# A change to a kernel

A Trainium2 kernel in raw Bass. Each change is traced through the code before it is run; then its result is given, and at the end why.

## The inputs

The reference program's inputs, by name, type and shape:

~~~text
x: float32 [64, 32, 256]
ctx_768: float32 [64, 257, 192]
mask_BxS2_bf1: bool [64, 257]
L0_xattn_Wq: float32 [256, 256]
L0_xattn_Wk: float32 [192, 256]
L0_xattn_Wv: float32 [192, 256]
L0_xattn_Wo: float32 [256, 256]
L0_attn_Wq: float32 [256, 256]
L0_attn_bq: float32 [256]
L0_attn_Wk: float32 [256, 256]
L0_attn_bk: float32 [256]
L0_attn_Wv: float32 [256, 256]
L0_attn_bv: float32 [256]
L0_ffn_Wr: float32 [256, 8]
L0_ffn_br: float32 [8]
L0_ffn_W1: float32 [8, 256, 1024]
L0_ffn_b1: float32 [8, 1024]
L0_ffn_W2: float32 [8, 1024, 512]
L0_ffn_b2: float32 [8, 512]
L0_ffn_W3: float32 [8, 512, 256]
L0_ffn_b3: float32 [8, 256]
~~~

## The kernel

This version passes the check below. Parts that the changes do not touch are left out, as marked.

~~~python
import math
from contextlib import ExitStack
import concourse.bass as bass
from concourse import mybir
F32 = mybir.dt.float32
F32R = mybir.dt.float32r
BF16 = mybir.dt.bfloat16
I32 = mybir.dt.int32
U8 = mybir.dt.uint8
ACT = mybir.ActivationFunctionType
ALU = mybir.AluOpType
AX = mybir.AxisListType
P = 128
EPS = 1e-5
MASKED = -1.0e30
def perceiver_kernel(nc, x, ctx_turned, last_turned, mask, Wq, Wk, Wv, Wo, lWq_turned, lbq, lWk_turned, lbk, lWv, lbv,
                     Wr, br, W1, b1, W2, b2, W3, b3, out):
    B, S, D = x.shape
    JM, C = ctx_turned.shape[2], Wk.shape[0]
    J = JM + 1
    HEADS, HD = 16, D // 16
    GROUPS = HEADS * S // P
    HG = HEADS // GROUPS
    HP = HG // 2
    BLOCK = HD + 1
    BT = P // S
    TILES = B * S // P
    C2 = C - P
    E = Wr.shape[1]
    F1, F2 = W1.shape[2], W2.shape[2]
    SLOTS = (B * S + E * (P - 1)) // P
    AHEAD = 5
    ROW = 2 * D
    N_TOKENS = B * S
    COLS1, COLS23 = D // P * F1, F1 // P * F2 + F2 // P * D
    W3_AT = F1 // P * F2
    BUFFERS1, BUFFERS23 = 3, 2
    HI, LO = 0, 1
    x_rows = x.rearrange("b s d -> (b s) d")
    out_rows = out.rearrange("b s d -> (b s) d")
    with ExitStack() as stack:
        address = {}
        def sb(name, shape, dt=F32):
            address[name] = -(-nc.sbuf_base // 32) * 32
            return stack.enter_context(nc.sbuf_tensor(name, shape, dt))
        def over(name, place, at, shape, dt=F32):
            return nc.alloc_sbuf_tensor_at(name, shape, dt, offset=address[place] + 4 * at, align_bytes=4)
        def sem(name):
            return stack.enter_context(nc.semaphore(name))
        def bank(name):
            return stack.enter_context(nc.psum_tensor(name, [P, 512], F32))
# ... lines 52 to 59 left out
        w23 = over("w23", "area", at23, [P, BUFFERS23, 2, COLS23], F32R)
        w1_raw = over("w1_raw", "area", 0, [P, BUFFERS1, 2, COLS1])[:, :, LO, :]
        w23_raw = over("w23_raw", "area", at23, [P, BUFFERS23, 2, COLS23])[:, :, LO, :]
        def place1(b, part):
            return (2 * b + part) * COLS1
        def place23(b, part):
            return at23 + (2 * b + part) * COLS23
# ... lines 67 to 91 left out
        mask_dram = nc.dram_tensor("mask_dram", (B, J), F32, kind="Internal").ap()
# ... lines 93 to 121 left out
        x3n = sb("x3n", [P, 2 * D])
        rows_dram = nc.dram_tensor("rows_dram", (N_TOKENS, ROW), F32, kind="Internal").ap()
# ... lines 124 to 131 left out
        before = sb("before", [P, P], BF16)
# ... lines 133 to 166 left out
        bias_cols = sb("bias_cols", [P, E * (F1 + F2) // P])
        slot_x = sb("slot_x", [P, AHEAD, ROW])
        ones_r = sb("ones_r", [P, P], F32R)
        y = sb("y", [P, AHEAD, D])
        h1_hi = sb("h1_hi", [P, F1 // P, P], F32R)
        b3_parts = sb("b3_parts", [P, E * D], F32R)
# ... lines 173 to 178 left out
        h1 = over("h1", "v", 0, [P, F1 // P, P])
        z2 = lqk[:, :, :].rearrange("p w s -> p (w s)")
        h1_parts = [h1_hi, sb("h1_lo", [P, F1 // P, P], F32R)]
        h2 = x3n[:, :].rearrange("p (f s) -> p f s", s=P)
        h2_parts = [over(name, place, 0, [P, F2 // P, P], F32R)[:, :, :] for name, place in (("h2_hi", "kT"), ("h2_lo", "xr"))]
        ps_z1 = [ps_p, ps_kv]
        ps_t1 = [ps_s[2], ps_s[0]]
        ps_z2, ps_t2, ps_y, ps_xT = ps_s[1], ps_s[3], ps_o, ps_m
# ... lines 187 to 204 left out
        slot_in = [sem(f"slot_in{i}") for i in range(AHEAD)]
# ... lines 206 to 211 left out
        t1_filled = sem("t1_filled")
        gelu1_done = sem("gelu1_done")
        h1_hi_done = sem("h1_hi_done")
        h1_done = sem("h1_done")
        z2_filled = sem("z2_filled")
        z2_copied = sem("z2_copied")
        t2_filled = sem("t2_filled")
        gelu2_done = sem("gelu2_done")
        h2_hi_done = sem("h2_hi_done")
        h2_done = sem("h2_done")
        y_filled = sem("y_filled")
        y_copied = sem("y_copied")
        y_done = sem("y_done")
        y_stored = [sem(f"y_stored{i}") for i in range(AHEAD)]
        w_in = sem("w_in")
        wq_in = sem("wq_in")
        k_in = sem("k_in")
        v_in = sem("v_in")
        consts = sem("consts")
        zeroed = sem("zeroed")
        wk_rounded = sem("wk_rounded")
        wk_split = sem("wk_split")
        wv_rounded = sem("wv_rounded")
# ... lines 235 to 282 left out
        out_stored = sem("out_stored")
        def alone(eng):
            eng.sem_inc(waits_ended, 1)
        def turn(T, e):
            if isinstance(T, int) and T < 2:
                return 2 * (T + 1) + {0: 0, 1: 1, 3: 2, 4: 3, 5: 4, 6: 5, 7: 6}[e]
            if isinstance(T, int) and T == TILES + 1:
                return 8 * T - 7 + {0: 0, 2: 1, 5: 2, 6: 3}[e]
            if isinstance(T, int) and T >= TILES - 1:
                return 7 * T + TILES - 6 + {0: 0, 3: 1, 2: 2, 4: 3, 5: 4, 6: 5, 7: 6}[e]
            return 8 * T - 5 + {0: 0, 1: 1, 3: 2, 2: 3, 4: 4, 5: 5, 6: 6, 7: 7}[e]
        def parts(T):
            if not isinstance(T, int):
                return True, True, True
            return T + 1 < TILES, 1 <= T <= TILES, 2 <= T <= TILES + 1
        def over_tiles(eng, iteration):
            for T in (-1, 0, 1):
                iteration(T)
            with eng.Fori(2, TILES - 2) as T:
                iteration(T)
            for T in (TILES - 2, TILES - 1, TILES, TILES + 1):
                iteration(T)
        def in_tiles(T):
            return not isinstance(T, int) or 0 <= T < TILES
        def next_rows(T):
            return 0 <= T + 2 < TILES if isinstance(T, int) else True
        def exists(T, k):
            return not isinstance(T, int) or 0 <= BT * T + k < B
        def over_slots(eng, step):
            for q in range(AHEAD):
                step(q, 0, q)
            with eng.Fori(1, SLOTS // AHEAD) as run:
                for q in range(AHEAD):
                    step(AHEAD * run + q, run, q)
            for i in range(SLOTS // AHEAD * AHEAD, SLOTS):
                step(i, i // AHEAD, i % AHEAD)
        def follows(i, n):
            return not isinstance(i, int) or i + n < SLOTS
        def turned_rows(i):
            return (xT_parts_1, xT_raw_1) if isinstance(i, int) and i == 1 else (xT_parts, xT_raw)
        def last_but_one(i):
            return follows(i, 1) and not follows(i, 2)
        def before_by(n, i, run, q):
            if isinstance(i, int) and i < n:
                return None
            return (run, q - n) if q >= n else (run - 1, q - n + AHEAD)
        def later(T, k, n):
            return T + (k + n) // BT, (k + n) % BT
        def flat3(ap):
            return ap.rearrange("p c s -> p (c s)")
        MAPPED, ROUTED = 25, 29
        PIECES = (slice(0, W3_AT // 2), slice(W3_AT // 2, W3_AT), slice(W3_AT, COLS23))
        ROUNDED_EARLY = [(0, None), (0, 0), (0, 1), (0, 2), (1, None)]
        EARLY = [(True, 0), (False, 0), (True, 1), (False, 1)]
        LATE = [(True, 2)]
# ... lines 338 to 341 left out
        def _(sp):
            def load_ctx(T, b):
                n = BT * T + b
                sp.dma_start(ctx_raw[:, b, :, :], ctx_turned[n].rearrange("(c p) j -> p c j", p=P)).then_inc(ctx_in[b], 16)
            def load_mask(T, b):
                sp.dma_start(mask_add[:, b, :], mask_dram[bass.ds(BT * T + b, 1), :].to_broadcast([P, J])).then_inc(mask_in[b], 16)
            def load_x(dst, T, s):
                sp.dma_start(dst[:, :], x_rows.rearrange("(t p) d -> t p d", p=P)[T]).then_inc(s, 16)
# ... lines 350 to 371 left out
            for i, w in enumerate((lbq, lbk)):
                sp.dma_start(lbias[:, 2 * i:2 * i + 2], w.rearrange("(c p) -> p c", p=P), allow_slow_non_contiguous=True).then_inc(w_in, 16)
            sp.dma_start(bv_rows[:, 0:D], lbv.rearrange("(o n) -> o n", o=1).to_broadcast([P, D])).then_inc(w_in, 16)
            sp.dma_start(br_rows[:, :], br.rearrange("(o n) -> o n", o=1).to_broadcast([P, E])).then_inc(w_in, 16)
# ... lines 376 to 389 left out
            ahead(1)
            sp.dma_start(bias_rows[0:E * F1 // P, :], b1.rearrange("e (c p) -> (e c) p", p=P)).then_inc(bias_in, 16)
            sp.dma_start(bias_rows[E * F1 // P:, :], b2.rearrange("e (c p) -> (e c) p", p=P)).then_inc(bias_in, 16)
            for row in (0, 32):
# ... lines 394 to 402 left out
            def load_first(e):
                sp.dma_start(w1_raw[:, e % BUFFERS1, :].rearrange("p (k n) -> p k n", n=F1),
                             W1[e].rearrange("(k p) n -> p k n", p=P)).then_inc(w1_in[e % BUFFERS1], 16)
            def load_other(e, piece):
                b, w, n = e % BUFFERS23, W2 if piece < 2 else W3, F2 if piece < 2 else D
                rows_of = slice(piece * F1 // 2, (piece + 1) * F1 // 2) if piece < 2 else slice(0, F2)
                sp.dma_start(w23_raw[:, b, PIECES[piece]].rearrange("p (k n) -> p k n", n=n),
                             w[e][rows_of, :].rearrange("(k p) n -> p k n", p=P)).then_inc(w23_in[b][piece], 16)
# ... lines 411 to 436 left out
        def _(pool):
# ... lines 438 to 457 left out
            def prepare_band():
                n = 6
                for base, mult, pattern in ((2, 1, [[-1, P]]), (2, -1, [[1, P]]),
                                            (0, 1, [[-S, BT], [0, S]]), (S - 1, -1, [[S, BT], [0, S]])):
                    view = band[:, :] if len(pattern) == 1 else band[:, :].rearrange("p (a b) -> p a b", b=S)
                    g.affine_select(out=view, in_=view, compare_op=ALU.is_ge, fill=MASKED, base=base,
                                    pattern=pattern, channel_multiplier=mult).then_inc(zeroed, 1)
                    n += 1
                    pool.wait_ge(zeroed, n)
# ... lines 467 to 485 left out
            def shift_ctx(T, b):
                n = BT * T + b
                pool.wait_ge(ctx_in[b], 16 * (T + 1))
                if isinstance(T, int) and T == 0 and b == 0:
                    pool.wait_ge(last_in, 16)
                g.tensor_tensor(ctx_raw[:, b, :, :], ctx_raw[:, b, :, :],
                                last_ctxT[:, :, bass.ds(n, 1)].to_broadcast([P, 2, JM]), ALU.subtract).then_inc(shifted, 1)
            def split_ctx(T, b):
                n = BT * T + b
                pool.wait_ge(split_hi, n + 1)
                g.tensor_tensor(ctx_parts[:, b % 2, 2:4, :], ctx_raw[:, b, :, :],
                                ctx_parts[:, b % 2, 0:2, :].bitcast(F32), ALU.subtract).then_inc(split_done, 1)
            def place_queries(b):
                g.tensor_tensor(qd[:, b, :, :].rearrange("p c (h s) -> p c h s", h=HP),
                                q[:, :, b * S:(b + 1) * S].unsqueeze(2).to_broadcast([P, 2, HP, S]),
                                head_mask[:, :].unsqueeze(1).unsqueeze(3).to_broadcast([P, 2, HP, S]), ALU.mult).then_inc(qd_done, 1)
            def keep_last_prob(n, k):
                pool.wait_ge(exp_done, GROUPS * (n + 1))
                pool.wait_ge(o_done, n - 1 if not (isinstance(n, int) and n < 2) else 0)
                alone(pool)
                g.tensor_copy(last_prob[:, k % 2, :], prob[:, :, JM:J].rearrange("p g o -> p (g o)")).then_inc(last_prob_kept, 1)
            def scale_of(i, t):
                pool.wait_ge(ln_moments[i], t + 1)
                alone(pool)
                g.tensor_scalar(var_eps[i][:, :], moments[i][:, 1:2], EPS, None, ALU.add).then_inc(ln_eps[i], 1)
                pool.wait_ge(ln_eps[i], t + 1)
                g.tensor_tensor(rstd[i][:, :], var_eps[i][:, :], neg_half[:, :], ALU.pow).then_inc(ln_rstd[i], 1)
            def iteration(T):
# ... lines 514 to 527 left out
                for k in range(BT):
                    n = BT * T + k
                    if k == 3 and has_out:
                        pool.wait_ge(m_emptied, turn(T, 6) + 1)
                        alone(pool)
                        g.tensor_scalar(band_shifted[:, :], band[:, :], lv[:, D:D + 1], None, ALU.add).then_inc(band_done, 1)
                    if in_tiles(T):
                        keep_last_prob(n, k)
# ... lines 536 to 552 left out
                if isinstance(T, int) and T == 1:
                    g.memset(b3_parts[:, :].bitcast(F32), 0.0).then_inc(b3_zeroed, 1)
                    g.memset(ones_r[:, :].bitcast(F32), 1.0).then_inc(b3_zeroed, 1)
                if isinstance(T, int) and T == TILES - 1:
                    pool.wait_ge(b3_zeroed, 2)
                    pool.wait_ge(b3_in, 32)
                    pool.wait_ge(last_prob_kept, B)
                    for row in (0, 32):
                        g.tensor_copy(b3_parts[row:row + 1, :], b3_raw[row:row + 1, :]).then_inc(b3_rounded, 1)
                    pool.wait_ge(b3_rounded, 2)
                    g.tensor_tensor(b3_parts[32:33, :], b3_raw[32:33, :], b3_parts[32:33, :].bitcast(F32), ALU.subtract).then_inc(b3_split, 1)
                    pool.wait_ge(b3_split, 1)
                if isinstance(T, int) and T == 0:
# ... lines 566 to 569 left out
            def gather_slot(i):
                q = i % AHEAD
                if i >= AHEAD:
                    pool.wait_ge(y_done, i - AHEAD + 1)
                    pool.wait_ge(y_stored[q], 16 * (i // AHEAD))
                g.indirect_dma_start(out=slot_x[:, q, :], out_offset=None, in_=rows_dram,
                                     in_offset=bass.IndirectOffsetOnAxis(ap=slot_ids[:, i, 0:1], axis=0),
                                     bounds_check=last_row, oob_is_err=False).then_inc(slot_in[q], 16)
            def lo_xT(i):
                pool.wait_ge(xT_hi_done, i + 1)
                pool.wait_ge(xT_copied, i + 1)
                places, raw = turned_rows(i)
                g.tensor_tensor(flat3(places[LO]), flat3(raw[:, :, :]), flat3(places[HI]).bitcast(F32),
                                ALU.subtract).then_inc(xT_done, 1)
            def lo_h1(i):
                for half in range(2):
                    fs = slice(half * F1 // P // 2, (half + 1) * F1 // P // 2)
                    pool.wait_ge(h1_hi_done, 2 * i + half + 1)
                    g.tensor_tensor(h1_parts[LO][:, fs, :], h1[:, fs, :], h1_parts[HI][:, fs, :].bitcast(F32), ALU.subtract).then_inc(h1_done, 1)
            def lo_h2(i):
                pool.wait_ge(h2_hi_done, i + 1)
                g.tensor_tensor(h2_parts[LO], h2, h2_parts[HI].bitcast(F32), ALU.subtract).then_inc(h2_done, 1)
            def add_residual(i):
                q = i % AHEAD
                pool.wait_ge(slot_in[q], 16 * (i // AHEAD + 1))
                pool.wait_ge(y_copied, i + 1)
                g.tensor_tensor(y[:, q, :], y[:, q, :], slot_x[:, q, 0:D], ALU.add).then_inc(y_done, 1)
            def scatter_slot(i):
                q = i % AHEAD
                pool.wait_ge(y_done, i + 1)
                g.indirect_dma_start(out=out_rows, out_offset=bass.IndirectOffsetOnAxis(ap=slot_ids[:, i, 1:2], axis=0),
                                     in_=y[:, q, :], in_offset=None, bounds_check=last_row, oob_is_err=False).then_inc(y_stored[q], 16)
            pool.reg_mov(last_row, N_TOKENS - 1)
            pool.wait_ge(rows_done, 16 * TILES)
            pool.wait_ge(route, MAPPED)
            gather_slot(0)
            gather_slot(1)
            pool.wait_ge(route, ROUTED)
            lo_xT(0)
# ... lines 609 to 611 left out
            for i in range(SLOTS):
                if i > 0:
                    add_residual(i - 1)
                if i + 3 < SLOTS:
                    gather_slot(i + 3)
                if i > 0:
                    scatter_slot(i - 1)
                if i + 2 < SLOTS:
                    lo_xT(i + 2)
                if not last_but_one(i):
                    lo_h2(i)
                if i + 1 < SLOTS:
                    lo_h1(i + 1)
                if last_but_one(i):
                    lo_h2(i)
            add_residual(SLOTS - 1)
            scatter_slot(SLOTS - 1)
        @block.scalar
        def _(act):
            a = nc.scalar
            def round_ctx(T, b):
                n = BT * T + b
                act.wait_ge(shifted, n + 1)
                if not (isinstance(T, int) and T == 0 and b < 2):
                    act.wait_ge(v_filled, n - 1)
                a.copy(ctx_parts[:, b % 2, 0:2, :], ctx_raw[:, b, :, :]).then_inc(split_hi, 1)
            def exponentials(n, k):
                for g in range(GROUPS):
                    act.wait_ge(s_masked, GROUPS * n + g + 1)
                    a.activation(prob[:, g, :], prob[:, g, :], ACT.Exp, bias=neg_max[:, g:g + 1], scale=-1.0).then_inc(exp_done, 1)
            def copy_k(n):
                act.wait_ge(k_filled, n + 1)
                a.copy(kT[:, :, 0:JM], ps_kv[:, :].rearrange("p (c j) -> p c j", c=2)).then_inc(k_copied, 1)
            def copy_v(n, k):
                act.wait_ge(v_filled, n + 1)
                a.copy(v[:, k % 2, :, :, 0:HD], ps_kv[:, :].rearrange("p (t h e) -> p t h e", t=2, h=HEADS)).then_inc(v_copied, 1)
            def copy_probT(n):
                act.wait_ge(p_filled, 2 * n + 2)
                a.copy(probT[:, 1, :], ps_p[:, :]).then_inc(p_copied[1], 1)
            def copy_q(T):
                act.wait_ge(m_filled, turn(T, 1) + 1)
                if not (isinstance(T, int) and T < 0):
                    act.wait_ge(qd_done, BT * (T + 1))
                a.copy(q[:, :, :].rearrange("p c s -> p (c s)"), ps_m[:, 0:2 * P]).then_inc(m_emptied, 1)
            def local_exponentials(T):
                act.wait_ge(m_emptied, turn(T, 0))
                a.activation(lprob[:, :], lprob[:, :], ACT.Exp, bias=lneg_max[:, 0:1], scale=-1.0,
                             accum_out=lrow_sum[:, 0:1]).then_inc(lexp_done, 1)
            def keep_x2(T):
                act.wait_ge(xn2_done, T)
                act.wait_ge(m_emptied, turn(T, 4))
                alone(act)
                a.copy(x2_kept[:, :], x2[:, :]).then_inc(x2_kept_done, 1)
            def keep_rows(T):
                act.wait_ge(xn3_done, T - 1)
                act.dma_start(rows_dram.rearrange("(t p) d -> t p d", p=P)[T - 2], x3n[:, :]).then_inc(rows_done, 16)
            def iteration(T):
                has_q, has_out, has_local = parts(T)
                if isinstance(T, int) and T < 0:
# ... lines 671 to 676 left out
                    act.wait_ge(k_in, 16 * 3)
                    a.copy(wkv_hi[:, 0, :, :], wkv[:, 0, :, :]).then_inc(wk_rounded, 1)
                    round_ctx(0, 0)
                    copy_q(T)
                    act.wait_ge(v_in, 16 * 3)
                    a.copy(wkv_hi[:, 1, :, :], wkv[:, 1, :, :]).then_inc(wv_rounded, 1)
                    copy_k(0)
                    round_ctx(0, 1)
# ... lines 685 to 708 left out
            def copy_xT(i):
                act.wait_ge(xT_filled, i + 1)
                places, raw = turned_rows(i)
                a.copy(flat3(places[HI]), ps_xT[:, 0:D]).then_inc(xT_hi_done, 1)
                a.copy(flat3(raw[:, :, :]), ps_xT[:, 0:D]).then_inc(xT_copied, 1)
            def copy_z1(i):
                for half in range(2):
                    act.wait_ge(z1_filled, 2 * i + half + 1)
                    a.copy(z1[:, half * F1 // 2:(half + 1) * F1 // 2], ps_z1[half][:, :]).then_inc(z1_copied, 1)
            def copy_y(i, q):
                act.wait_ge(y_filled, i + 1)
                alone(act)
                a.copy(y[:, q, :], ps_y[:, 0:D]).then_inc(y_copied, 1)
            def copy_z2(i):
                act.wait_ge(z2_filled, i + 1)
                a.copy(z2, ps_z2[:, :]).then_inc(z2_copied, 1)
            def first_layer(i, e):
                for half in range(2):
                    act.wait_ge(t1_filled, 2 * i + half + 1)
                    alone(act)
                    for c in range(4):
                        f = 4 * half + c
                        last = a.activation(h1[:, f, :], ps_t1[half][:, c * P:(c + 1) * P], ACT.Gelu,
                                            bias=bias_cols[:, bass.ds(e * (F1 // P) + f, 1)])
                    last.then_inc(gelu1_done, 1)
                    act.wait_ge(gelu1_done, 2 * i + half + 1)
                    a.copy(h1_parts[HI][:, 4 * half:4 * half + 4, :], h1[:, 4 * half:4 * half + 4, :]).then_inc(h1_hi_done, 1)
            def second_layer(i, e):
                act.wait_ge(t2_filled, i + 1)
                alone(act)
                for c in range(F2 // P):
                    last = a.activation(h2[:, c, :], ps_t2[:, c * P:(c + 1) * P], ACT.Gelu,
                                        bias=bias_cols[:, bass.ds(e * (F2 // P) + E * F1 // P + c, 1)])
                last.then_inc(gelu2_done, 1)
                act.wait_ge(gelu2_done, i + 1)
                a.copy(h2_parts[HI], h2).then_inc(h2_hi_done, 1)
            def expert_of(i):
                return act.value_load(slot_expert_int[0:1, bass.ds(i, 1)], min_val=0, max_val=E - 1)
            act.wait_ge(route, 1)
            for e, piece in ROUNDED_EARLY:
                if piece is None:
                    act.wait_ge(w1_in[e], 16)
                    a.copy(w1[:, e, HI, :], w1_raw[:, e, :]).then_inc(early_rounded, 1)
                else:
                    act.wait_ge(w23_in[e][piece], 16)
                    a.copy(w23[:, e, HI, PIECES[piece]], w23_raw[:, e, PIECES[piece]]).then_inc(early_rounded, 1)
            act.wait_ge(bias_turned, 1)
            a.copy(bias_cols[:, :], ps_s[3][:, 0:E * (F1 + F2) // P]).then_inc(bias_done, 1)
            act.wait_ge(bias_done, 1)
            a.activation(row_inv[:, 0:1], neg_half[:, :], ACT.Gelu, bias=neg_half[:, 0:1])
            act.wait_ge(route, ROUTED)
            copy_xT(0)
            copy_xT(1)
            copy_z1(0)
            first_layer(0, expert_of(0))
            copy_z1(1)
            def slot(i, run, q):
                copy_z2(i)
                if not follows(i, 1):
                    copy_y(i - 1, q - 1)
                if follows(i, 2):
                    copy_xT(i + 2)
                if not last_but_one(i):
                    second_layer(i, expert_of(i))
                if follows(i, 1):
                    first_layer(i + 1, expert_of(i + 1))
                if last_but_one(i):
                    second_layer(i, expert_of(i))
                if follows(i, 2):
                    copy_z1(i + 2)
                if not last_but_one(i):
                    copy_y(i, q)
            over_slots(act, slot)
        @block.vector
        def _(dve):
            d = nc.vector
            def f32(ap):
                return ap.bitcast(F32)
            def last_rows():
                dve.wait_ge(last_step, 1)
                d.tensor_copy(last_vT[:, :, :], ps_o[:, 0:2 * B].rearrange("p (c b) -> p c b", c=2)).then_inc(last_copied, 1)
            def moments_of(i, t, src):
                d.bn_stats(stats[i][:, :], src).then_inc(ln_stats[i], 1)
                dve.wait_ge(ln_stats[i], t + 1)
                alone(dve)
                d.bn_aggr(moments[i][:, :], stats[i][:, :]).then_inc(ln_moments[i], 1)
            def normalise(i, t, src, dst, done):
                dve.wait_ge(ln_rstd[i], t + 1)
                d.tensor_scalar(dst, src, moments[i][:, 0:1], rstd[i][:, 0:1], ALU.subtract, ALU.mult).then_inc(done, 1)
            def mask_scores(T, n, k, groups):
                dve.wait_ge(s_filled, n + 1)
                dve.wait_ge(mask_in[k], 16 * (T + 1))
                dve.wait_ge(last_prob_kept, n)
                alone(dve)
                for r in groups:
                    d.tensor_tensor_reduce(prob[:, r, :], ps_s[r][:, 0:J], mask_add[:, k, :], -(HD ** -0.5), 3.0e38,
                                           ALU.add, ALU.min, neg_max[:, r:r + 1]).then_inc(s_masked, 1)
            def finish_batch(T, k):
                n = BT * T + k
# ... lines 808 to 811 left out
                d.tensor_tensor(row_sum[:, :], weighed[:, :, HD:BLOCK].rearrange("p g o -> p (g o)"),
                                last_prob[:, k % 2, :], ALU.add).then_inc(sum_done, 1)
                dve.wait_ge(sum_done, n + 1)
                d.reciprocal(row_inv[:, :], row_sum[:, :]).then_inc(inv_done, 1)
# ... lines 816 to 820 left out
            def copy_probT(n):
                dve.wait_ge(p_filled, 2 * n + 1)
                d.tensor_copy(probT[:, 0, :], ps_p[:, :]).then_inc(p_copied[0], 1)
            def middle(T, k):
# ... lines 825 to 832 left out
                if k == 1 and has_local:
# ... lines 834 to 840 left out
                        d.scalar_tensor_tensor(out=x3, in0=ps_m[:, 2 * P:4 * P], scalar=lrow_inv[:, 0:1], in1=x2_kept[:, :],
                                               op0=ALU.mult, op1=ALU.add).then_inc(m_emptied, 1)
                if k == 3 and (has_out or has_local):
                    dve.wait_ge(m_filled, turn(T, 6) + 1)
# ... lines 845 to 850 left out
            def fuse_local_weights(k):
                if k == 2:
                    dve.wait_ge(fused_filled, 1)
                    d.tensor_copy(lw_qk[:, :, :], ps_m[:, :].rearrange("p (c n) -> p c n", c=2)).then_inc(fused_copied, 1)
                else:
                    dve.wait_ge(fused_filled, 2)
                    d.tensor_copy(lq_bias[:, :], ps_m[:, 0:2]).then_inc(fused_copied, 1)
                    d.tensor_copy(lw_v[:, :, D:D + 1].rearrange("p c o -> p (c o)"), ps_m[:, 2:4]).then_inc(fused_copied, 1)
                    d.tensor_copy(bv_rows[:, D:D + 1], ps_m[:, 4:5]).then_inc(fused_copied, 1)
            def add_input(T):
                t = T - 1
                dve.wait_ge(m_filled, turn(T, 3) + 1)
                dve.wait_ge(xr_in, 16 * (t + 1))
                if not (isinstance(T, int) and T < 2):
                    dve.wait_ge(x2_kept_done, t)
                d.tensor_tensor(x2[:, :], ps_m[:, 0:D], xr[:, :], ALU.add).then_inc(m_emptied, 1)
                dve.wait_ge(m_emptied, turn(T, 3) + 1)
                moments_of(1, t, x2[:, :])
# ... lines 869 to 900 left out
            def split_first_rows(i, done):
                d.tensor_tensor(wkv_lo[:, i, 0, :], wkv[:, i, 0, :], f32(wkv_hi[:, i, 0, :]), ALU.subtract).then_inc(done, 1)
            def split_last_rows(i, done):
                d.tensor_tensor(wkv_hi[C2:P, i, 1, :], wkv[C2:P, i, 1, :], f32(wkv_hi[C2:P, i, 1, :]), ALU.subtract).then_inc(done, 1)
# ... lines 905 to 963 left out
            def then(ins):
                steps[0] += 1
                ins.then_inc(route, 1)
                dve.wait_ge(route, steps[0])
            def by_tile(ap):
                return ap.rearrange("p e t -> p t e")
            def over_experts(ap):
                return ap.unsqueeze(1).to_broadcast([P, E, TILES])
            def over_all_tiles(ap):
                return ap.unsqueeze(2).to_broadcast([P, E, TILES])
# ... lines 974 to 1027 left out
            for first_matrix, e in EARLY + LATE:
# ... lines 1029 to 1032 left out
                for n, (piece_in, columns) in enumerate(pieces):
# ... lines 1034 to 1037 left out
                    if early:
                        dve.wait_ge(early_rounded, ROUNDED_EARLY.index((e, None if first_matrix else n)) + 1)
                    for at in range(columns.start, columns.stop, 512):
                        part = slice(at, at + 512)
                        if not early:
                            d.tensor_copy(w[:, b, HI, part], raw[:, b, part]).then_inc(rounded, 1)
                            k += 1
                            dve.wait_ge(rounded, k)
                        last = d.tensor_tensor(w[:, b, LO, part], raw[:, b, part], f32(w[:, b, HI, part]), ALU.subtract)
                        if at + 512 == columns.stop:
                            last.then_inc(ready, 1)
                        elif early:
                            last.then_inc(rounded, 1)
                            k += 1
                            dve.wait_ge(rounded, k)
        @block.tensor
        def _(pe):
            t = nc.tensor
            chunks = lambda hi, lo: ((0, hi, 0), (1, hi, 1), (2, hi, 0), (3, hi, 1), (0, lo, 0))
            def keys(n, buffer):
                pe.wait_ge(split_done, n + 1)
                pe.wait_ge(v_copied, n)
                for half in range(2):
                    for i, (c, w, r) in enumerate(chunks(wkv_hi, wkv_lo)):
                        last = t.matmul(ps_kv[:, half * JM:(half + 1) * JM], w[:, 0, r, half * P:(half + 1) * P], ctx_parts[:, buffer, c, :],
                                        start=(i == 0), stop=(i == 4))
                last.then_inc(k_filled, 1)
            def values(n, buffer):
                pe.wait_ge(k_copied, n + 1)
                for jt in range(2):
                    for i, (c, w, r) in enumerate(chunks(wkv_hi, wkv_lo)):
                        last = t.matmul(ps_kv[:, jt * D:(jt + 1) * D], ctx_parts[:, buffer, c, jt * P:(jt + 1) * P], w[:, 1, r, :],
                                        start=(i == 0), stop=(i == 4))
                last.then_inc(v_filled, 1)
            def scores(n, k):
                pe.wait_ge(k_copied, n + 1)
                pe.wait_ge(qd_done, n + 1)
                pe.wait_ge(s_masked, GROUPS * n)
                for half in range(2):
                    for r in range(GROUPS):
                        rows = slice(r * 2 * HD, (r + 1) * 2 * HD)
                        last = t.matmul(ps_s[r][half * HP * S:(half + 1) * HP * S, 0:J], qd[rows, k, half, :], kT[rows, half, 0:J],
                                        start=True, stop=True)
                last.then_inc(s_filled, 1)
# ... lines 1082 to 1095 left out
            def transpose_probs(n, jt):
                if jt == 0:
                    pe.wait_ge(p_copied[1], n)
                else:
                    pe.wait_ge(p_copied[0], n + 1)
                for g in range(GROUPS):
                    if jt == 0:
                        pe.wait_ge(exp_done, GROUPS * n + g + 1)
                    last = t.transpose(ps_p[:, g * P:(g + 1) * P], prob[:, g, jt * P:(jt + 1) * P], ident[:, :])
                last.then_inc(p_filled, 1)
            def keep_clock(n):
                for _ in range(n):
                    t.transpose(ps_s[0][:, 0:P], ident[:, :], ident[:, :])
            def my_turn(T, e):
                pe.wait_ge(m_emptied, turn(T, e))
# ... lines 1111 to 1135 left out
            def turn_next_rows(T):
                _, _, has_local = parts(T)
                my_turn(T, 0)
                if isinstance(T, int) and T == 1:
                    pe.wait_ge(fused_copied, 4)
                pe.wait_ge(xn1_done, T + 2)
                for c in range(2):
                    last = t.transpose(ps_m[:, c * P:(c + 1) * P], xn1[:, c * P:(c + 1) * P], ident[:, :])
                if not has_local:
                    last.then_inc(m_filled, 1)
            def queries(T):
                if isinstance(T, int) and T < 0:
                    pe.wait_ge(wq_in, 16)
                my_turn(T, 1)
                for half in range(2):
                    for c in range(2):
                        last = t.matmul(ps_m[:, half * P:(half + 1) * P], wq[:, c, half * P:(half + 1) * P],
                                        turned0[:, c * P:(c + 1) * P], start=(c == 0), stop=(c == 1))
                last.then_inc(m_filled, 1)
            def router_logits(T):
                _, has_out, _ = parts(T)
                my_turn(T, 6)
                for c in range(2):
                    last = t.matmul(ps_m[:, D + E:D + 2 * E], turned4[:, (2 + c) * P:(3 + c) * P], wr[:, c, :], start=(c == 0), stop=(c == 1))
                if not has_out:
                    last.then_inc(m_filled, 1)
# ... lines 1162 to 1207 left out
            def last_rows():
                pe.wait_ge(last_in, 16)
                for half in range(2):
                    for c, rows_c in ((0, P), (1, C2)):
                        last = t.matmul(ps_o[:, half * B:(half + 1) * B], wkv[0:rows_c, 1, c, half * P:(half + 1) * P],
                                        last_ctxT[0:rows_c, c, :], start=(c == 0), stop=(c == 1))
                last.then_inc(last_step, 1)
# ... lines 1215 to 1276 left out
            t.matmul(ps_m[:, 0:n_et], before[:, :], chosen_flat, start=True, stop=True)
            t.matmul(ps_m[:, n_et:2 * n_et], ones_bf[:, :], chosen_flat, start=True, stop=True).then_inc(chosen_counted, 1)
            t.transpose(ps_s[3][:, 0:n_b], bias_rows[:, :], ident[0:n_b, 0:n_b]).then_inc(bias_turned, 1)
            for T in range(TILES):
# ... lines 1281 to 1285 left out
            PRODUCTS = ((HI, HI), (HI, LO), (LO, HI))
            def weight(w, buffer, part, at, n):
                return w[:, bass.ds(buffer, 1), part, at:at + n].rearrange("p o n -> p (o n)")
            def turn_x(i, run, q):
                pe.wait_ge(slot_in[q], 16 * (run + 1))
                pe.wait_ge(xT_copied, i)
                for c in range(2):
                    last = t.transpose(ps_xT[:, c * P:(c + 1) * P], slot_x[:, q, D + c * P:D + (c + 1) * P], ident[:, :])
                last.then_inc(xT_filled, 1)
            def layer1_half(i, e, half, products):
                places, _ = turned_rows(i)
                for xp, wp in products:
                    if half == 0 and xp == LO:
                        pe.wait_ge(xT_done, i + 1)
                    for c in range(2):
                        last = t.matmul(ps_z1[half][:, :], places[xp][:, c, :], weight(w1, e % BUFFERS1, wp, c * F1 + half * 512, 512),
                                        start=(xp == HI and wp == HI and c == 0), stop=(xp == LO and c == 1))
                if products[-1][0] == LO:
                    last.then_inc(z1_filled, 1)
            def layer1(i, e, between=None):
                pe.wait_ge(w1_ready, e + 1)
                pe.wait_ge(xT_hi_done, i + 1)
                for half in range(2):
                    pe.wait_ge(z1_copied, 2 * i - 1 + half if follows_first(i) else 0)
                    layer1_half(i, e, half, PRODUCTS)
                    if between is not None and half == 0:
                        between()
            def first_layer1(e):
                pe.wait_ge(w1_ready, e + 1)
                pe.wait_ge(xT_hi_done, 1)
                for half in range(2):
                    layer1_half(0, e, half, PRODUCTS[0:2])
                turn_x(1, 0, 1)
                for half in range(2):
                    layer1_half(0, e, half, PRODUCTS[2:3])
            def follows_first(i):
                return not isinstance(i, int) or i > 0
            def turn_z1_half(i, half):
                pe.wait_ge(z1_copied, 2 * i + half + 1)
                pe.wait_ge(h1_hi_done, 2 * i)
                for c in range(4):
                    f = 4 * half + c
                    last = t.transpose(ps_t1[half][:, c * P:(c + 1) * P], z1[:, f * P:(f + 1) * P], ident[:, :])
                last.then_inc(t1_filled, 1)
            def turn_z1(i):
                for half in range(2):
                    turn_z1_half(i, half)
            def layer2(i, e):
                pe.wait_ge(z2_copied, i)
                for products in (PRODUCTS[0:2], PRODUCTS[2:3]):
                    for half in range(2):
                        pe.wait_ge(w23_ready, 3 * e + half + 1)
                        for hp, wp in products:
                            for f in range(4 * half, 4 * half + 4):
                                if wp == HI and f == 4 * half:
                                    pe.wait_ge(h1_done if hp == LO else h1_hi_done, 2 * i + half + 1)
                                last = t.matmul(ps_z2[:, :], h1_parts[hp][:, f, :], weight(w23, e % BUFFERS23, wp, f * F2, F2),
                                                start=(hp == HI and wp == HI and f == 0), stop=(hp == LO and f == F1 // P - 1))
                last.then_inc(z2_filled, 1)
            def turn_z2(i):
                pe.wait_ge(z2_copied, i + 1)
                pe.wait_ge(h2_hi_done, i)
                for c in range(F2 // P):
                    last = t.transpose(ps_t2[:, c * P:(c + 1) * P], z2[:, c * P:(c + 1) * P], ident[:, :])
                last.then_inc(t2_filled, 1)
            def layer3(i, e):
                pe.wait_ge(w23_ready, 3 * e + 3)
                pe.wait_ge(h2_hi_done, i + 1)
                pe.wait_ge(y_copied, i)
                t.matmul(ps_y[:, 0:D], ones_r[:, :], b3_parts[:, bass.ds(e * D, D)], start=True, stop=False)
                for hp, wp in PRODUCTS:
                    if hp == LO:
                        pe.wait_ge(h2_done, i + 1)
                    for c in range(F2 // P):
                        last = t.matmul(ps_y[:, 0:D], h2_parts[hp][:, c, :], weight(w23, e % BUFFERS23, wp, W3_AT + c * D, D),
                                        start=False, stop=(hp == LO and c == F2 // P - 1))
                last.then_inc(y_filled, 1)
            def expert_of(i):
                return pe.value_load(slot_expert_int[0:1, bass.ds(i, 1)], min_val=0, max_val=E - 1)
            pe.wait_ge(b3_split, 1)
            pe.wait_ge(b3_zeroed, 2)
            pe.wait_ge(route, ROUTED)
            experts = [expert_of(i) for i in range(2)]
            turn_x(0, 0, 0)
            first_layer1(experts[0])
            turn_z1_half(0, 0)
            layer1(1, experts[1], between=lambda: turn_z1_half(0, 1))
            def slot(i, run, q):
                expert = expert_of(i)
                layer2(i, expert)
                if postponed:
                    layer3(i - 1, postponed.pop())
                if follows(i, 2):
                    ahead = expert_of(i + 2)
                    turn_x(i + 2, run + (q + 2) // AHEAD, (q + 2) % AHEAD)
                if follows(i, 1):
                    turn_z1(i + 1)
                turn_z2(i)
                if follows(i, 2):
                    layer1(i + 2, ahead)
                if last_but_one(i):
                    postponed.append(expert)
                else:
                    layer3(i, expert)
            postponed = []
            over_slots(pe, slot)
_INS = ['x', 'ctx_turned', 'ctx_last', 'mask_BxS2_bf1', 'L0_xattn_Wq', 'L0_xattn_Wk', 'L0_xattn_Wv', 'L0_xattn_Wo',
        'L0_attn_Wq', 'L0_attn_bq', 'L0_attn_Wk', 'L0_attn_bk', 'L0_attn_Wv', 'L0_attn_bv',
        'L0_ffn_Wr', 'L0_ffn_br', 'L0_ffn_W1', 'L0_ffn_b1', 'L0_ffn_W2', 'L0_ffn_b2', 'L0_ffn_W3', 'L0_ffn_b3']
_OUTS = [((64, 32, 256), 'float32')]
def kernel(**inputs):
# ... lines 1397 to 1408 left out
    for name in _INS:
# ... lines 1410 to 1413 left out
        args.append(nc.dram_tensor(f"in_{name}_dram", a.shape, _mybir.dt.from_np(a.dtype), kind="ExternalInput").ap())
    for i, (shape, dtype) in enumerate(_OUTS):
        dt = _mybir.dt.from_np(_np.dtype(dtype))
        args.append(nc.dram_tensor(f"out_{i}_dram", shape, dt, kind="ExternalOutput").ap())
# ... lines 1418 to 1422 left out
~~~

## The check

Each version is built for the chip and then run in the instruction-level simulator with its race detector on. The run must end, and the outputs must be finite and agree with the reference within bounds. A version can fail by a data race, a semaphore race, a deadlock, NaN or inf, wrong values, a read of memory that it has not written, or a refusal by the build. The simulator fills memory that was never written with NaN and refuses most reads of bytes that still belong to an earlier tile. The race detector takes semaphore waits and drains, with what follows from them, as order. Queue order serves between TensorE's matmuls and transposes, except in the row-tile case below; on another engine it does not order a compute instruction's write after an earlier compute instruction's read, whatever the distance. It also counts as data races, when nothing orders them, two engines on one PSUM bank and 32-partition quadrant, reads included; two matmuls from different row tiles of one tiling mode into one bank and quadrant; and two Pool instructions in which different Q7 cores both read or both write the same 16 partitions, the cores being counted from each operand's start partition. A wait on an engine's compute instruction covers its earlier compute instructions. Most reads of SBUF or PSUM bytes last written under another tensor's name are refused, padding included.

## Change 1, to the kernel above

~~~diff
--- before.py
+++ after.py
@@ -320,6 +320,9 @@
             return not isinstance(i, int) or i + n < SLOTS
         def turned_rows(i):
             return (xT_parts_1, xT_raw_1) if isinstance(i, int) and i == 1 else (xT_parts, xT_raw)
+        LAST = SLOTS - 1
+        def is_last(i):
+            return isinstance(i, int) and i == LAST
         def last_but_one(i):
             return follows(i, 1) and not follows(i, 2)
         def before_by(n, i, run, q):
@@ -584,7 +587,7 @@
             def lo_h1(i):
                 for half in range(2):
                     fs = slice(half * F1 // P // 2, (half + 1) * F1 // P // 2)
-                    pool.wait_ge(h1_hi_done, 2 * i + half + 1)
+                    pool.wait_ge(h1_hi_done, 2 * i + (2 if i == LAST else 1) * (half + 1))
                     g.tensor_tensor(h1_parts[LO][:, fs, :], h1[:, fs, :], h1_parts[HI][:, fs, :].bitcast(F32), ALU.subtract).then_inc(h1_done, 1)
             def lo_h2(i):
                 pool.wait_ge(h2_hi_done, i + 1)
@@ -618,14 +621,13 @@
                     scatter_slot(i - 1)
                 if i + 2 < SLOTS:
                     lo_xT(i + 2)
-                if not last_but_one(i):
+                if not last_but_one(i) and i != LAST:
                     lo_h2(i)
                 if i + 1 < SLOTS:
                     lo_h1(i + 1)
                 if last_but_one(i):
                     lo_h2(i)
-            add_residual(SLOTS - 1)
-            scatter_slot(SLOTS - 1)
+            scatter_slot(LAST)
         @block.scalar
         def _(act):
             a = nc.scalar
@@ -733,6 +735,27 @@
                     last.then_inc(gelu1_done, 1)
                     act.wait_ge(gelu1_done, 2 * i + half + 1)
                     a.copy(h1_parts[HI][:, 4 * half:4 * half + 4, :], h1[:, 4 * half:4 * half + 4, :]).then_inc(h1_hi_done, 1)
+            def first_layer_last(e):
+                for pair in range(4):
+                    act.wait_ge(t1_filled, 2 * LAST + pair // 2 + 1)
+                    alone(act)
+                    for c in range(2):
+                        f = 2 * pair + c
+                        last = a.activation(h1[:, f, :], ps_t1[pair // 2][:, f % 4 * P:(f % 4 + 1) * P], ACT.Gelu,
+                                            bias=bias_cols[:, bass.ds(e * (F1 // P) + f, 1)])
+                    last.then_inc(gelu1_done, 1)
+                    act.wait_ge(gelu1_done, 2 * LAST + pair + 1)
+                    a.copy(h1_parts[HI][:, 2 * pair:2 * pair + 2, :], h1[:, 2 * pair:2 * pair + 2, :]).then_inc(h1_hi_done, 1)
+            def second_layer_last(e):
+                act.wait_ge(t2_filled, SLOTS)
+                for pair in range(2):
+                    alone(act)
+                    for c in range(2 * pair, 2 * pair + 2):
+                        last = a.activation(h2[:, c, :], ps_t2[:, c * P:(c + 1) * P], ACT.Gelu,
+                                            bias=bias_cols[:, bass.ds(e * (F2 // P) + E * F1 // P + c, 1)])
+                    last.then_inc(gelu2_done, 1)
+                    act.wait_ge(gelu2_done, LAST + pair + 1)
+                    a.copy(h2_parts[HI][:, 2 * pair:2 * pair + 2, :], h2[:, 2 * pair:2 * pair + 2, :]).then_inc(h2_hi_done, 1)
             def second_layer(i, e):
                 act.wait_ge(t2_filled, i + 1)
                 alone(act)
@@ -764,20 +787,21 @@
             copy_z1(1)
             def slot(i, run, q):
                 copy_z2(i)
-                if not follows(i, 1):
+                if is_last(i):
+                    second_layer_last(expert_of(i))
                     copy_y(i - 1, q - 1)
+                    return
                 if follows(i, 2):
                     copy_xT(i + 2)
-                if not last_but_one(i):
+                if last_but_one(i):
+                    first_layer_last(expert_of(i + 1))
                     second_layer(i, expert_of(i))
-                if follows(i, 1):
-                    first_layer(i + 1, expert_of(i + 1))
-                if last_but_one(i):
-                    second_layer(i, expert_of(i))
+                    return
+                second_layer(i, expert_of(i))
+                first_layer(i + 1, expert_of(i + 1))
                 if follows(i, 2):
                     copy_z1(i + 2)
-                if not last_but_one(i):
-                    copy_y(i, q)
+                copy_y(i, q)
             over_slots(act, slot)
         @block.vector
         def _(dve):
@@ -1050,6 +1074,13 @@
                             last.then_inc(rounded, 1)
                             k += 1
                             dve.wait_ge(rounded, k)
+            for pair in range(2):
+                dve.wait_ge(h2_hi_done, LAST + pair + 1)
+                d.tensor_tensor(h2_parts[LO][:, 2 * pair:2 * pair + 2, :], h2[:, 2 * pair:2 * pair + 2, :],
+                                f32(h2_parts[HI][:, 2 * pair:2 * pair + 2, :]), ALU.subtract).then_inc(h2_done, 1)
+            dve.wait_ge(y_filled, SLOTS)
+            dve.wait_ge(slot_in[LAST % AHEAD], 16 * (LAST // AHEAD + 1))
+            d.tensor_tensor(y[:, LAST % AHEAD, :], ps_y[:, 0:D], slot_x[:, LAST % AHEAD, 0:D], ALU.add).then_inc(y_done, 1)
         @block.tensor
         def _(pe):
             t = nc.tensor
@@ -1337,8 +1368,12 @@
                         pe.wait_ge(w23_ready, 3 * e + half + 1)
                         for hp, wp in products:
                             for f in range(4 * half, 4 * half + 4):
-                                if wp == HI and f == 4 * half:
-                                    pe.wait_ge(h1_done if hp == LO else h1_hi_done, 2 * i + half + 1)
+                                if hp == LO and f == 4 * half:
+                                    pe.wait_ge(h1_done, 2 * i + half + 1)
+                                elif wp == HI and is_last(i) and f % 2 == 0:
+                                    pe.wait_ge(h1_hi_done, 2 * i + f // 2 + 1)
+                                elif wp == HI and not is_last(i) and f == 4 * half:
+                                    pe.wait_ge(h1_hi_done, 2 * i + half + 1)
                                 last = t.matmul(ps_z2[:, :], h1_parts[hp][:, f, :], weight(w23, e % BUFFERS23, wp, f * F2, F2),
                                                 start=(hp == HI and wp == HI and f == 0), stop=(hp == LO and f == F1 // P - 1))
                 last.then_inc(z2_filled, 1)
@@ -1348,17 +1383,33 @@
                 for c in range(F2 // P):
                     last = t.transpose(ps_t2[:, c * P:(c + 1) * P], z2[:, c * P:(c + 1) * P], ident[:, :])
                 last.then_inc(t2_filled, 1)
-            def layer3(i, e):
+            def layer3_products(e, products, chunks):
+                for hp, wp in products:
+                    for c in chunks:
+                        last = t.matmul(ps_y[:, 0:D], h2_parts[hp][:, c, :], weight(w23, e % BUFFERS23, wp, W3_AT + c * D, D),
+                                        start=False, stop=(hp == LO and c == F2 // P - 1))
+                return last
+            def layer3_hi(i, e):
                 pe.wait_ge(w23_ready, 3 * e + 3)
                 pe.wait_ge(h2_hi_done, i + 1)
                 pe.wait_ge(y_copied, i)
                 t.matmul(ps_y[:, 0:D], ones_r[:, :], b3_parts[:, bass.ds(e * D, D)], start=True, stop=False)
-                for hp, wp in PRODUCTS:
-                    if hp == LO:
-                        pe.wait_ge(h2_done, i + 1)
-                    for c in range(F2 // P):
-                        last = t.matmul(ps_y[:, 0:D], h2_parts[hp][:, c, :], weight(w23, e % BUFFERS23, wp, W3_AT + c * D, D),
-                                        start=False, stop=(hp == LO and c == F2 // P - 1))
+                layer3_products(e, PRODUCTS[0:2], range(F2 // P))
+            def layer3_lo(i, e):
+                pe.wait_ge(h2_done, i + 1)
+                layer3_products(e, PRODUCTS[2:3], range(F2 // P)).then_inc(y_filled, 1)
+            def layer3(i, e):
+                layer3_hi(i, e)
+                layer3_lo(i, e)
+            def layer3_last(e):
+                pe.wait_ge(y_copied, LAST)
+                t.matmul(ps_y[:, 0:D], ones_r[:, :], b3_parts[:, bass.ds(e * D, D)], start=True, stop=False)
+                for pair in range(2):
+                    pe.wait_ge(h2_hi_done, LAST + pair + 1)
+                    layer3_products(e, PRODUCTS[0:2], range(2 * pair, 2 * pair + 2))
+                for pair in range(2):
+                    pe.wait_ge(h2_done, LAST + pair + 1)
+                    last = layer3_products(e, PRODUCTS[2:3], range(2 * pair, 2 * pair + 2))
                 last.then_inc(y_filled, 1)
             def expert_of(i):
                 return pe.value_load(slot_expert_int[0:1, bass.ds(i, 1)], min_val=0, max_val=E - 1)
@@ -1373,8 +1424,14 @@
             def slot(i, run, q):
                 expert = expert_of(i)
                 layer2(i, expert)
-                if postponed:
-                    layer3(i - 1, postponed.pop())
+                if is_last(i):
+                    other = postponed.pop()
+                    layer3_hi(i - 1, other)
+                    turn_z2(i)
+                    layer3_lo(i - 1, other)
+                    keep_clock(11)
+                    layer3_last(expert)
+                    return
                 if follows(i, 2):
                     ahead = expert_of(i + 2)
                     turn_x(i + 2, run + (q + 2) // AHEAD, (q + 2) % AHEAD)
~~~

### Trace

**Step 1. The hunks in order.**
- `LAST = SLOTS - 1` and `is_last`: new names.
- Pool `lo_h1`: the `h1_hi_done` wait for LAST becomes `2*LAST + 2*(half+1)`.
- Pool main loop: `lo_h2(LAST)` and `add_residual(LAST)` go; `scatter_slot(LAST)` stays.
- ACT `first_layer_last`, `second_layer_last`: work in pairs of chunks; touch h1, h2, HI parts, `gelu1_done`, `h1_hi_done`, `gelu2_done`, `h2_hi_done`.
- ACT `slot`: reordered at the end; LAST has no `copy_y(LAST)`.
- DVE tail: writes `h2_parts[LO]` for LAST, adds `ps_y` to `slot_x` into `y`; increments `h2_done` twice and `y_done` once.
- PE `layer2`: per-pair `h1_hi_done` waits for LAST.
- PE `layer3` is split into hi, lo and last; `w23_ready` is absent from `layer3_last`.
- PE `slot(LAST)`: `layer3_hi(LAST-1)`, `turn_z2(LAST)`, `layer3_lo(LAST-1)`, `keep_clock(11)`, `layer3_last`.

**Step 2. Counts of the first layer.** Slots 0 to LAST-1 give two increments of `h1_hi_done` each, so 2·LAST stand before `first_layer_last`. Its pairs bring 2·LAST+1 to 2·LAST+4. `lo_h1(LAST)` waits for 2·LAST+2, then 2·LAST+4; half 0 covers chunks 0 to 3, written by pairs 0 and 1. `layer2(LAST)` with f = 0, 2, 4, 6 waits for 2·LAST + 1, 2, 3, 4. The wait `act.wait_ge(gelu1_done, 2 * LAST + pair + 1)` agrees with its increments. `i == LAST` in `lo_h1` sees Python integers, because Pool's loop is a plain `range`. These counts hold.

**Step 3. Does ACT's new order block?** In slot LAST-1, ACT runs `copy_z2`, `first_layer_last`, `second_layer(LAST-1)`. PE in that slot runs `layer2(LAST-1)`, `turn_z1(LAST)`, `turn_z2(LAST-1)`, then postpones layer 3. Slot LAST: ACT `copy_z2(LAST)` needs `layer2(LAST)`, which needs `h1_done` from `lo_h1(LAST)`. Pool reaches that before `lo_h2(LAST-1)`. Then `second_layer_last` needs `t2_filled >= SLOTS` from `turn_z2(LAST)`; `copy_y(LAST-1)` needs `layer3_lo(LAST-1)`, which needs Pool's `lo_h2(LAST-1)`. No cycle shows.

**Step 4. Who protects `h2` now?** `second_layer_last` writes `h2[:, c, :]` on ACT after `act.wait_ge(t2_filled, SLOTS)`. The earlier reader is Pool: `lo_h2(LAST-1)` subtracts from `h2`, followed by `.then_inc(h2_done, 1)`. Before the change PE ran the whole `layer3(LAST-1)`, with `pe.wait_ge(h2_done, i + 1)`, ahead of `turn_z2(LAST)`; so `t2_filled` carried that Pool read to ACT. The new code runs:

`layer3_hi(i - 1, other)` / `turn_z2(i)` / `layer3_lo(i - 1, other)`

The `h2_done` wait now sits in `layer3_lo`, after `turn_z2`. Is there another path from Pool's `lo_h2(LAST-1)` to ACT?
- `layer3_hi(LAST-1)` waits on `w23_ready`, `h2_hi_done >= LAST` and `y_copied >= LAST-1`. None follows from that Pool instruction.
- `turn_z2(LAST)` waits on `z2_copied >= SLOTS` and `h2_hi_done >= LAST`, both raised by ACT.
- `layer2(LAST)` waits on `h1_done >= 2*LAST+2`, from Pool's `lo_h1(LAST)`. In Pool's iteration LAST-1 the order is `lo_h1(i + 1)` and then `if last_but_one(i): lo_h2(i)`. A wait on `lo_h1(LAST)` covers Pool's earlier compute instructions, not the later `lo_h2(LAST-1)`.
- `alone(act)` only increments `waits_ended`.

So ACT's write of `h2` for LAST has no order after Pool's read of `h2` for LAST-1. The same holds for ACT's copy into `h2_parts[HI]`, which Pool also reads there. This is a data race on every schedule, as order is taken from waits.

**Step 5. Does `h2_parts[LO]` fare better?** The DVE tail writes it after `dve.wait_ge(h2_hi_done, LAST + pair + 1)`, raised in `second_layer_last`. PE reads `h2_parts[LO]` for LAST-1 in `layer3_lo(LAST-1)`, after `turn_z2(LAST)`. ACT's chain starts from `t2_filled`, which covers PE only up to `turn_z2`. DVE's write is therefore unordered with PE's read, and with Pool's own write in `lo_h2(LAST-1)`. The Trainium skill's architecture page says the engines run in parallel and synchronize only through semaphores, and no semaphore joins these. A second data race in SBUF stands.

**Step 6. Can other increments meet `h2_done`?** Pool gives LAST increments in all, and `layer3_lo(LAST-1)` waits for `h2_done >= LAST`. DVE's first increment is not ordered after Pool's last one, since step 4 found no path. So LAST can be reached by LAST-1 Pool increments plus one from DVE: a semaphore race, which is met after ACT has already written `h2`.

**Step 7. And `y_done`?** `scatter_slot(LAST-1)` waits for `y_done >= LAST`. Pool's `add_residual(LAST-1)` waits for `y_copied >= LAST`; PE's `layer3_last` starts from that same count. DVE's final add follows `y_filled >= SLOTS` and `slot_in`, neither of which follows from Pool's residual add. DVE's increment could stand in for Pool's. This is another semaphore race, later still.

**Step 8. `layer3_last` without `w23_ready`.** `layer2(LAST)` waits up to `3*e + 2`, while W3 is piece 2. `layer3_hi(LAST-1, other)` waited for `3*other + 3`, which covers expert e only when other is at least e. The LO products wait on DVE's `h2_done`, issued after DVE's weight code; the HI products do not. The experts are runtime values and part of the weight loop is left out, so this remains a possible race only.

**Step 9. Legality and the remaining additions.** DVE's final add takes one input from PSUM (`ps_y`) and one from SBUF; the skill's PSUM page allows at most one PSUM tensor input. Its writer, `layer3_last`, signals `y_filled` on its last matmul, and the wait for SLOTS needs all of them. The `slot_in` wait covers `slot_x`. `keep_clock(11)` writes `ps_s[0]`, which is `ps_t1[1]`; its last readers are in `first_layer_last`, and PE's wait on `h1_hi_done` 2·LAST+4 in `layer2(LAST)` covers ACT's reads. That closes.

**Step 10. Weighing.** The h2 overwrite of step 4 comes first in the run: ACT's gelu for LAST starts as soon as `t2_filled` arrives, before DVE can make any competing increment. It does not depend on data or schedule. The h2_lo race and the two semaphore races come behind it, and the W3 wait is only possible. The forecast is that the version fails on a data race, `h2` between Pool's `lo_h2(LAST-1)` and ACT's `second_layer_last`, with a semaphore race as the nearest alternative report.

Verdict before the run: it fails with a data race (chance of passing: 4 in 100).

### Result

The version failed with a data race.

~~~text
RaceCondition: Single-core race (core 0)
WRITE(x3n) without proper synchronization with prior op READ(x3n) which is Pool instruction #561, but this WRITE is only synchronized with Pool instructions through #560.
Prior Instruction I-1250 :  PL TensorTensor wait:S[h2_hi_done]>=22 out=[dt.float32r@h2_lo_79_set:[[512, 128], [1, 512]]] in=[dt.float32@x3n_set:[[512, 128], [1, 512]], dt.float32@h2_hi_78_set:[[512, 128], [1, 512]]] op=AluOpType.subtract  update:S[h2_done]++1
Current Instruction I-3504 : ACT Activation out=[dt.float32@x3n_set:[[512, 128], [1, 128]]] in=[dt.float32@ps_s3_set:[[512, 128], [1, 128]], dt.float32@bias_cols_set:R[Activation_tmp_3502][[96, 128], [1, 1]], 1, 0] func=ActivationFunctionType.Gelu 
~~~

## Trying a fix

Step 4 found it: Pool I-1250, waiting `h2_hi_done>=22`, is `lo_h2(LAST-1)` with LAST 22; ACT I-3504 is the first gelu of `second_layer_last`. Pool #561 is that read, and ACT's order reaches only #560. Steps 5 to 8 name the kindred gaps, mended too.

~~~diff
--- before.py
+++ after.py
@@ -749,4 +749,5 @@
             def second_layer_last(e):
                 act.wait_ge(t2_filled, SLOTS)
+                act.wait_ge(h2_done, LAST)
                 for pair in range(2):
                     alone(act)
@@ -1075,4 +1076,5 @@
                             k += 1
                             dve.wait_ge(rounded, k)
+            dve.wait_ge(y_filled, LAST)
             for pair in range(2):
                 dve.wait_ge(h2_hi_done, LAST + pair + 1)
@@ -1080,4 +1082,5 @@
                                 f32(h2_parts[HI][:, 2 * pair:2 * pair + 2, :]), ALU.subtract).then_inc(h2_done, 1)
             dve.wait_ge(y_filled, SLOTS)
+            dve.wait_ge(y_done, LAST)
             dve.wait_ge(slot_in[LAST % AHEAD], 16 * (LAST // AHEAD + 1))
             d.tensor_tensor(y[:, LAST % AHEAD, :], ps_y[:, 0:D], slot_x[:, LAST % AHEAD, 0:D], ALU.add).then_inc(y_done, 1)
@@ -1403,4 +1406,5 @@
                 layer3_lo(i, e)
             def layer3_last(e):
+                pe.wait_ge(w23_ready, 3 * e + 3)
                 pe.wait_ge(y_copied, LAST)
                 t.matmul(ps_y[:, 0:D], ones_r[:, :], b3_parts[:, bass.ds(e * D, D)], start=True, stop=False)
~~~

ACT now waits for all 22 Pool increments of `h2_done`, so DVE's increments follow them. `y_filled >= LAST` puts DVE's `h2_lo` write after `layer3_lo(LAST-1)`; `y_done >= LAST` orders the final add's increment; the W3 wait is restored. None of the four waits needs work behind itself, so no cycle shows. The remaining risk is a left-out wait that relied on the old order, which weighs little. Chance of passing: 83 in 100.

The patched version passed the check.

The pass confirms that the four waits together leave no reported race; none was run alone, so the `y_filled`, `y_done` and `w23_ready` hunks are not proven singly, and the patched version was not run on a chip. The patch cures the fault. It gives up ACT's overlap of its last gelus with Pool's `lo_h2(LAST-1)` and DVE's freedom to run ahead of `layer3_lo(LAST-1)`; pairs and split layer 3 stay.

## Why change 1 failed

The rule, in the check's text: semaphore waits and drains, with what follows from them, are taken as order. A write on ACT therefore needs such a path from an earlier read on Pool. Before the change PE met `h2_done` in `layer3(i - 1, ...)` ahead of `turn_z2(i)`, so `t2_filled` carried Pool's read.

A chip would be exposed too: the Trainium skill's architecture page says engines synchronize only through semaphores and calls unsynced access a real hazard. The chip was not run.

The trace in hindsight. Step 4 decided it. The message stops at the first race, so the failing run did not test steps 5 to 7. The code bears them out, and the patched version has none of the three: ACT's `h2_done` wait and DVE's `dve.wait_ge(y_filled, LAST)` order the LO part and its increments, and `dve.wait_ge(y_done, LAST)` places DVE's last increment after Pool's. Step 8's doubt rested on left-out weight code and runtime experts. No run showed it as a fault, but `pe.wait_ge(w23_ready, 3 * e + 3)` in `layer3_last` now gives the HI products the same wait that `layer3_hi` has.

To carry over. When a block is split and a signalling instruction is moved ahead of part of it, list the waits and the accesses that now come after the signal, and for each buffer reused behind that signal check that its last reads and writes, on whichever engine, are still ordered before the reuse.
